# A change to a kernel

A Trainium2 kernel in raw Bass. Each change is traced through the code before it is run; then its result is given, and at the end why.

## The inputs

From the reference program:

~~~python
kernel_name = 'mk_vit_tower_postln_d2_tok_img1024_r4_203a34'
~~~

The reference program's inputs, by name, type and shape:

~~~text
x: float32 [4, 1, 512, 256]
L0_tok_w_qkv: float32 [768, 256]
L0_tok_b_qkv: float32 [768]
L0_tok_w_out: float32 [256, 256]
L0_tok_b_out: float32 [256]
L0_attn_wq: float32 [256, 256]
L0_attn_wk: float32 [256, 256]
L0_attn_wv: float32 [256, 256]
L0_attn_wg: float32 [256, 256]
L0_attn_wo: float32 [256, 256]
L0_ffn_router_weight: float32 [8, 256]
L0_ffn_router_bias: float32 [8]
L0_ffn_gate_up_proj: float32 [8, 256, 1024]
L0_ffn_gate_up_bias: float32 [8, 1024]
L0_ffn_down_proj: float32 [8, 512, 256]
L0_ffn_down_bias: float32 [8, 256]
L1_attn_Wq: float32 [256, 272]
L1_attn_bq: float32 [272]
L1_attn_Wk: float32 [256, 256]
L1_attn_bk: float32 [256]
L1_attn_Wv: float32 [256, 256]
L1_attn_bv: float32 [256]
L1_attn_Wo: float32 [256, 256]
L1_attn_bo: float32 [256]
L1_attn_qn_w: float32 [16]
L1_attn_kn_w: float32 [16]
L1_ffn_gate_w: float32 [8, 256]
L1_ffn_expert_bias: float32 [8]
L1_ffn_w_up: float32 [8, 352, 256]
L1_ffn_w_down: float32 [8, 256, 352]
L1_ffn_shared_w_up: float32 [352, 256]
L1_ffn_shared_w_down: float32 [256, 352]
~~~

## The kernel

This version passes the check below. Parts that the changes do not touch are left out, as marked.

~~~python
from contextlib import ExitStack
import numpy as np
import concourse.bass as bass
from concourse import mybir
F32 = mybir.dt.float32
BF16 = mybir.dt.bfloat16
I32 = mybir.dt.int32
U32 = mybir.dt.uint32
ALU = mybir.AluOpType
ACT = mybir.ActivationFunctionType
AX_X = mybir.AxisListType.X
P = 128
B = 4
S = 512
D = 256
H = 16
HD = D // H
KD = D // P
TT = S // P
NT = B * TT
HG = H // 4
Q_PART = (0, 0, 0, 1, 1, 2)
K_PART = (0, 1, 2, 0, 1, 0)
SK = HD * len(Q_PART)
E = 8
FI = 512
# ... lines 27 to 33 stand in the diff
RMS_EPS = 1e-6
class Chain:
    def __init__(self, eng, sem):
        self.eng, self.sem, self.n = eng, sem, 0
    def mark(self, ins):
        ins.then_inc(self.sem, 1)
# ... lines 40 to 55 left out
def attention_order(kind):
    softmax = kind != "ret"
    if kind == "tok":
        prepare = [(3, "qk", 0), (5, "qk", 2), (7, "qk", 1), (9, "qk", 3)]
    else:
        prepare = [(3, "turn_h", 0), (3, "turn_h", 1)] + [(4 + t, "rows", t) for t in range(TT)]
        if kind == "rms":
            prepare += [(5 + t, "square", t) for t in range(TT)] + [(8, "root", 0), (9, "norm", 0)]
        prepare += [(10 + i, "qk", f) for i, f in enumerate((0, 2, 1, 3))]
# ... lines 65 to 68 left out
    if kind != "tok":
# ... lines 70 to 73 left out
    items = [(what, 0, i) for _, what, i in prepare]
    if not softmax:
        items += [("values_in", 0, t) for t in range(TT)]
    for u in range(-lead, B * H):
# ... lines 78 to 80 left out
        if softmax and u + lead < B * H:
# ... lines 82 to 101 left out
        elif b + ahead < B:
            items += [(what, b + ahead, i) for at, what, i in prepare if at == h]
    items += [("values", B - 1, 2 * (HG - 1)), ("values", B - 1, 2 * HG - 1)]
    items += [(what, B - 2, i) for at, what, i in finish if at >= H]
    items += [(what, B - 1, i) for _, what, i in finish]
    return items
def attention(nc, kind, env, dram):
    tok, ret, rmsn = kind == "tok", kind == "ret", kind == "rms"
    softmax = not ret
    htok, ident = env["htok"], env["ident"]
    scratch = dram["scratch"]
    NW = {"tok": 768, "ret": 1024, "rms": 784}[kind]
    WV = NW - 512
    P_SLOTS = 6
    PCOLS = TT * S if softmax else TT * S - P * (1 + 2 + 3)
    order = attention_order(kind)
    ring_items = [x for x in order if x[0] in ("turn_h", "rows", "qk", "row_max", "turn_max", "values_in")]
    ring_at = {use: n for n, use in enumerate(ring_items)}
    out_uses = [x for x in order if x[0] in ("turn_o", "turn_back", "project_o", "turn_r", "route")]
    out_at = {use: n for n, use in enumerate(out_uses)}
# ... lines 122 to 126 left out
    with ExitStack() as ctx:
        def sb(name, shape, dt=F32):
            return ctx.enter_context(nc.sbuf_tensor(f"{kind}_{name}", shape, dt))
        def ps(name, shape, dt=F32):
            return ctx.enter_context(nc.psum_tensor(f"{kind}_{name}", shape, dt))
        sem = semaphores(nc, ctx, f"{kind}_")
        w_in = sb("w_in", [P, KD, NW])
        w_o = sb("w_o", [P, KD, D])
        loads = [(w_in[:, :, :], dram[f"{kind}_w_in"].rearrange("(k p) n -> p k n", p=P)),
                 (w_o[:, :, :], dram[f"{kind}_w_o"].rearrange("(k p) n -> p k n", p=P))]
        if softmax:
            bias_o = sb("bias_o", [P, D])
            loads.append((bias_o[:, :], dram[f"{kind}_b_o"].partition_broadcast(P)))
# ... lines 140 to 143 left out
        if tok:
            bias_qk = sb("bias_qk", [P, 4])
            bias_v = sb("bias_v", [P, D])
            loads += [(bias_qk[:, :], dram["tok_b_qk"]), (bias_v[:, :], dram["tok_b_v"].partition_broadcast(P))]
        if rmsn:
# ... lines 149 to 153 left out
            squares = sb("squares", [P, 2, S])
            gate = sb("gate", [P, 2, TT, H])
            graw = sb("graw", [P, H])
            loads += [(bias_in[:, :], dram["rms_b_in"].partition_broadcast(P)), (norm_w[:, :], dram["rms_norm_w"])]
        if ret:
# ... lines 159 to 161 left out
            gate = sb("gate", [P, 2, TT, D])
            xcos = sb("xcos", [P, S])
            xsin = sb("xsin", [P, S])
            loads += [(causal[:, :], dram["causal"]),
                      (cos[:, :, :, :].rearrange("p t a r -> p t (a r)"), dram["cos"].rearrange("(t p) r -> p t r", p=P)),
                      (sin[:, :, :, :].rearrange("p t a r -> p t (a r)"), dram["sin"].rearrange("(t p) r -> p t r", p=P))]
        if not tok:
            router = sb("router", [P, KD, E])
            loads.append((router[:, :, :], dram[f"{kind}_router"].rearrange("(k p) e -> p k e", p=P)))
# ... lines 171 to 174 left out
            rot = sb("rot", [P, TT, S])
        ht = sb("ht", [P, 2, KD, S])
        left = sb("left", [P, 2, S])
        parts = sb("parts", [P, 2, 3, S], BF16)
        qs = sb("qs", [SK + 3, 2, H, S], BF16)
        ks = sb("ks", [SK + 3, 2, H, S], BF16)
        v = sb("v", [P, TT, H, 32])
        prob = sb("prob", [P, P_SLOTS, PCOLS])
        ot = sb("ot", [P, HG, S])
        otok = sb("otok", [P, TT, D])
        ot2 = sb("ot2", [P, KD, S])
        ring = ps("ring", [P, 2, S])
        score = ps("score", [P, 2, 2, S])
        valps = ps("valps", [P, S])
        outps = ps("outps", [P, S])
# ... lines 190 to 251 left out
        block = ctx.enter_context(nc.Block())
        @block.sync
        def _(sp):
            for dst, src in loads:
                sp.dma_start(dst, src).then_inc(weights_in, 16)
            for hook in env.get(f"{kind}_dmas", ()):
                hook(sp)
            def load_x(b):
                if b >= 2:
                    sp.wait_ge(ring_filled, ring_at["values_in", b - 2, TT - 1] + 1)
                sp.dma_start(ht[:, b % 2, :, :],
                             dram["x"].rearrange("(k p) n -> p k n", p=P)[:, :, b * S:(b + 1) * S]).then_inc(x_in[b % 2], 16)
            def save_parts(b, f):
                n = nth["split", b, f]
                heads = slice(8 * (f % 2), 8 * (f % 2) + 8)
                sp.wait_ge(parts_ready, n + 1)
                for g, part in enumerate(K_PART if f // 2 else Q_PART):
                    sp.dma_start(scratch[b, f // 2, HD * g:HD * g + HD, heads, :].rearrange("d h n -> h d n"),
                                 parts[:, n % 2, part, :]).then_inc(parts_saved[n % 2], 16)
            def stack(b, f):
                n = nth["split", b, f]
                heads = slice(8 * (f % 2), 8 * (f % 2) + 8)
                sp.wait_ge(parts_saved[n % 2], 96 * (n // 2 + 1))
                if b >= 2:
                    sp.wait_ge(score_filled, 2 * (H * (b - 2) + 8 * (f % 2) + 8))
                sp.dma_start((ks if f // 2 else qs)[0:SK, b % 2, heads, :].rearrange("p h n -> p (h n)"),
                             scratch[b, f // 2, :, heads, :].rearrange("p h n -> p (h n)")
                             ).then_inc(stacked[2 * (b % 2) + f % 2], 16)
            def max_rows(b, i):
                sp.wait_ge(mparts_ready, 2 * b + i + 1)
                for j in range(3):
                    sp.dma_start(qs[SK + j:SK + j + 1, b % 2, 8 * i:8 * i + 8, :].rearrange("o h (t q) -> o (h t) q", q=P),
                                 mparts[:, j, :]).then_inc(maxrows_in[i], 16)
            late = []
            for what, b, i in order:
# ... lines 287 to 289 left out
                if what == "values_in" and tok and i == TT - 1 and b + 2 < B:
# ... lines 291 to 308 left out
        @block.gpsimd
        def _(pool):
# ... lines 311 to 317 left out
            for what, b, i in order:
# ... lines 319 to 346 left out
                if what == "values_in" and rmsn:
                    pool.wait_ge(gexp_ready, n + 1)
                    pool.tensor_scalar(gate[:, b % 2, i, :], gate[:, b % 2, i, :], 1.0, None,
                                       ALU.add).then_inc(gate_ready, 1)
                if what == "deviation":
                    t = TT * b
                    pool.wait_ge(stats_ready, t + TT)
                    chain.mark(pool.tensor_scalar(rstd[:, t:t + TT], mv[:, t:t + TT, 1], 1.0, LN_EPS,
                                                  ALU.mult, ALU.add))
# ... lines 356 to 358 left out
        @block.tensor
        def _(pe):
# ... lines 361 to 417 left out
            def scores(b, i):
# ... lines 419 to 439 left out
                else:
                    if hh:
                        pe.wait_ge(prob_ready, hh)
                    for j, (kt, qt, nq, at) in enumerate(OFF):
# ... lines 444 to 446 left out
            def values(b, i):
# ... lines 448 to 458 left out
                if softmax:
                    blocks = [(kt, 0, TT, S * kt) for kt in (2 * piece, 2 * piece + 1)]
                else:
                    off = [(kt, qt, nq, S + S * (j // 2) + at) for j, (kt, qt, nq, at) in enumerate(OFF)]
                    blocks = [off[0], DIAG[0], off[2]] if piece == 0 else [off[1]] + DIAG[1:]
                for n, (kt, qt, nq, at) in enumerate(blocks):
# ... lines 465 to 515 left out
        @block.scalar
        def _(act):
            act.wait_ge(weights_in, 16 * len(loads))
            for what, b, i in order:
# ... lines 520 to 526 left out
                if what == "square":
# ... lines 528 to 575 left out
                if what == "values_in" and ret:
# ... lines 577 to 584 left out
                    act.activation(gate[:, b % 2, i, :], src[:, D:2 * D], ACT.Silu).then_inc(gate_ready, 1)
                if what == "values_in" and rmsn:
# ... lines 587 to 589 left out
                    act.activation(gate[:, b % 2, i, :], graw[:, :], ACT.Exp, scale=-1.0).then_inc(gexp_ready, 1)
# ... lines 591 to 597 left out
        def _(dve):
# ... lines 599 to 604 left out
            for what, b, i in order:
                n = nth[what, b, i]
                if what == "rows":
# ... lines 608 to 613 left out
                    else:
# ... lines 615 to 619 left out
                        dve.tensor_tensor(quad(xsin[:, :]), quad(src), both(sin[:, i, :, :]),
                                          ALU.mult).then_inc(rows_ready, 1)
# ... lines 622 to 627 left out
                if what == "norm":
# ... lines 629 to 631 left out
                    for t in range(TT):
                        r = spread(rms[:, 1, t, :].rearrange("p (a o) -> p a o", o=1), [P, 32, HD])
                        dve.tensor_tensor(heads(rot[:, t, :]), heads(rot[:, t, :]), r, ALU.mult).then_inc(rot_ready, 1)
                if what == "qk":
# ... lines 636 to 643 left out
                    elif rmsn:
                        dve.scalar_tensor_tensor(out=left[:, n % 2, :], in0=src, scalar=norm_w[:, i // 2:i // 2 + 1],
                                                 in1=part0, op0=ALU.mult, op1=ALU.subtract).then_inc(left_ready, 1)
# ... lines 647 to 652 left out
                if what == "turn_max":
# ... lines 654 to 657 left out
                    dve.tensor_scalar(negm[:, 0, :], src[0:H * TT // 2, 0:P], -1.0, None, ALU.mult).then_inc(negm_ready, 1)
# ... lines 659 to 670 left out
                if what == "scores" and ret and i % 2 == 0:
# ... lines 672 to 676 left out
                    dve.tensor_tensor(prob[:, hh % P_SLOTS, 0:S].rearrange("p (t n) -> p t n", n=P),
                                      score[:, 0, 0, :].rearrange("p (t n) -> p t n", n=P),
                                      spread(causal[:, :].rearrange("p (t n) -> p t n", t=1), [P, TT, P]),
                                      ALU.mult).then_inc(prob_diag, 1)
                if what == "turn_o":
# ... lines 682 to 685 left out
                    if ret:
                        dve.wait_ge(gate_ready, n + 1)
                        dve.tensor_tensor(heads(otok[:, i, :]), o[:, :, 0:HD], heads(gate[:, b % 2, i, :]),
                                          ALU.mult).then_inc(otok_ready, 1)
                        continue
                    r = rden[:, i, :]
                    if rmsn:
                        dve.wait_ge(gate_ready, n + 1)
                        chain.mark(dve.tensor_tensor(r, o[:, :, HD], gate[:, b % 2, i, :], ALU.mult))
# ... lines 695 to 699 left out
                    dve.tensor_tensor(heads(otok[:, i, :]), o[:, :, 0:HD],
                                      spread(r.rearrange("p (h o) -> p h o", o=1), [P, H, HD]),
                                      ALU.mult).then_inc(otok_ready, 1)
# ... lines 703 to 722 left out
                if what == "layernorm":
                    t = TT * b
                    dve.wait_ge(rstd_ready, b + 1)
                    for n in range(t, t + TT):
                        dve.tensor_scalar(htok[:, n, :], htok[:, n, :], mv[:, n, 0:1], rstd[:, n:n + 1],
                                          ALU.subtract, ALU.mult).then_inc(normed, 1)
# ... lines 729 to 732 left out
def moe(nc, layer, env, dram):
    first = layer == 0
    htok, ident = env["htok"], env["ident"]
    rows_in, rows_out = dram[f"slots{layer}"], dram[f"results{layer}"]
    XT = F32 if first else BF16
    with ExitStack() as outer:
        def sbo(name, shape, dt=F32):
            return outer.enter_context(nc.sbuf_tensor(f"m{layer}_{name}", shape, dt))
# ... lines 741 to 751 left out
        with ExitStack() as ctx:
            def sb(name, shape, dt=F32):
                return ctx.enter_context(nc.sbuf_tensor(f"r{layer}_{name}", shape, dt))
            def ps(name, shape, dt=F32):
                return ctx.enter_context(nc.psum_tensor(f"r{layer}_{name}", shape, dt))
            sem = semaphores(nc, ctx, f"r{layer}_")
            rb = sb("rb", [P, E])
            iota = sb("iota", [P, NS])
            before = sb("before", [P, P])
# ... lines 761 to 784 left out
            places = ps("places", [P, S])
            counts = ps("counts", [P, S])[:, 0:E]
            sofar = sb("sofar", [P, 2, NT, E])
            loads = [(rb[:, :], dram[f"r{layer}_b"].partition_broadcast(P)),
                     (iota[:, :], dram["iota"].partition_broadcast(P)),
                     (before[:, :], dram["before"]),
                     (upto[:, :, :].rearrange("p a b -> p (a b)"), dram["upto"].partition_broadcast(P))]
            if first:
                late = [(w_gu[:, :, e, :], dram["m0_w_gu"][e].rearrange("(k p) n -> p k n", p=P)) for e in range(E)]
                late += [(w_dn[:, :, e, :], dram["m0_w_dn"][e].rearrange("(k p) n -> p k n", p=P)) for e in range(E)]
                late += [(b_gu[:, e, :], dram["m0_b_gu"][e].partition_broadcast(P)) for e in range(E)]
                late += [(b_dn[:, e, :], dram["m0_b_dn"][e].partition_broadcast(P)) for e in range(E)]
            else:
                hT = sb("hT", [P, KD, NT * P])
                turned = ps("turned", [P, 2, S])
# ... lines 800 to 802 left out
                hid = sb("hid", [P, 2, HIDP // P, S])
                scaled = sb("scaled", [P, NT, 2, D], BF16)
                shup = ps("shup", [P, 2, S])
                shdn = ps("shdn", [P, 2, S])
                late = [(s_up[:, :, :], dram["s_up"].rearrange("(k p) n -> p k n", p=P)),
                        (s_dn[:, :, :], dram["s_dn"].rearrange("(k p) n -> p k n", p=P))]
# ... lines 809 to 829 left out
            HC = HIDP // P
            block = ctx.enter_context(nc.Block())
            @block.sync
            def _(sp):
                for dst, src in loads:
                    sp.dma_start(dst, src).then_inc(loaded, 16)
                for dst, src in late:
                    sp.dma_start(dst, src).then_inc(weights_in, 16)
                if not first:
                    for i in range(2 * E):
                        e, up = i // 2, i % 2 == 0
                        if i >= 2:
                            sp.wait_ge(cast_done, i - 1)
                        n = KD * HIDP if up else HC * D
                        src = dram["m1_w_up" if up else "m1_w_dn"][e].rearrange("(k p) n -> p k n", p=P)
                        sp.dma_start(raw[:, i % 2, 0:n].rearrange("p (k n) -> p k n", k=KD if up else HC),
                                     src).then_inc(raw_in[i % 2], 16)
                else:
                    sp.wait_ge(weights_in, 16 * len(late))
            @block.tensor
            def _(pe):
# ... lines 851 to 859 left out
                def shared_up(b):
# ... lines 861 to 863 left out
                    for c in range(HC):
# ... lines 865 to 867 left out
                        for k in range(KD):
                            mm = pe.matmul(shup[:, u % 2, :], s_up[:, k, P * c:P * c + P],
                                           hT[:, k, S * b:S * b + S], start=(k == 0), stop=(k == KD - 1))
# ... lines 871 to 896 left out
                if not first:
                    for b in range(B):
                        if b + 1 < B:
                            shared_up(b + 1)
                        if b + 2 < B:
                            turn(b + 2)
                        shared_down(b)
            @block.scalar
            def _(act):
# ... lines 906 to 910 left out
                if not first:
                    def take(u):
                        act.wait_ge(turned_filled, u + 1)
                        b, k = u // KD, u % KD
                        act.activation(hT[:, k, S * b:S * b + S], turned[:, u % 2, :], ACT.Copy).then_inc(ht_ready, 1)
                    def cast(i):
                        e, up = i // 2, i % 2 == 0
                        n = KD * HIDP if up else HC * D
                        act.wait_ge(raw_in[i % 2], 16 * (i // 2 + 1))
                        dst = (w_up if up else w_dn)[:, e, :, :].rearrange("p k n -> p (k n)")
                        act.activation(dst, raw[:, i % 2, 0:n], ACT.Copy).then_inc(cast_done, 1)
                    def relu(b):
                        for c in range(HC):
                            act.wait_ge(up_filled, HC * b + c + 1)
                            if b >= 2 and c == 0:
                                act.wait_ge(dn_filled, 2 * (b - 1))
                            act.activation(hid[:, b % 2, c, :], shup[:, (HC * b + c) % 2, :],
                                           ACT.Relu).then_inc(relu_ready, 1)
                    take(0)
                    take(1)
                    for b in range(B):
                        relu(b)
                        if b + 1 < B:
# ... lines 934 to 937 left out
            @block.gpsimd
            def _(pool):
                pool.memset(ones[:, :], 1.0).then_inc(ones_set, 1)
                pool.wait_ge(slots_ready, 1)
                pool.wait_ge(*env["slots_cleared"][layer])
                for n in range(NT):
                    if not first:
                        pool.wait_ge(scaled_ready, n + 1)
                    for k in range(2):
                        src = htok[:, n, :] if first else scaled[:, n, k, :]
                        pool.indirect_dma_start(rows_in, bass.IndirectOffsetOnAxis(ap=slot[:, n, k:k + 1], axis=0),
                                                src, None).then_inc(sent, 16)
                pool.wait_ge(sent, 16 * 2 * NT)
            @block.vector
            def _(dve):
# ... lines 953 to 961 left out
                if first:
# ... lines 963 to 969 left out
                    then(dve.tensor_tensor(score[:, :, :], score[:, :, :], over_experts(total[:, :]), ALU.mult))
# ... lines 971 to 990 left out
                step, at = 1, 0
                while step < NT:
                    dve.tensor_copy(sofar[:, 1 - at, 0:step, :], sofar[:, at, 0:step, :])
                    then(dve.tensor_tensor(sofar[:, 1 - at, step:NT, :], sofar[:, at, step:NT, :],
                                           sofar[:, at, 0:NT - step, :], ALU.add))
                    step, at = 2 * step, 1 - at
                dve.tensor_copy(sofar[:, 1, :, :], sofar[:, 0, :, :]).then_inc(sofar_ready, 1)
                for k in range(2):
                    chain.mark(dve.tensor_tensor(prod[:, k, :, :], pick[:, k, :, :], score[:, :, :], ALU.mult))
# ... lines 1000 to 1007 left out
                then(dve.tensor_tensor(tri[:, :, :], upto[:, :, :],
                                       spread(tiles[:, :].rearrange("p (a b) -> p a b", a=1), [P, E, E]), ALU.mult))
                then(dve.tensor_reduce(upto_e[:, :], tri[:, :, :], AX_X, ALU.add))
                then(dve.tensor_tensor(base[:, :], upto_e[:, :], tiles[:, :], ALU.subtract))
                then(dve.tensor_scalar(base[:, :], base[:, :], float(P), None, ALU.mult))
                then(dve.tensor_tensor(place[:, :, :], places[:, 0:NT * E].rearrange("p (n e) -> p n e", e=E),
                                       over_tiles(base[:, :]), ALU.add))
                for k in range(2):
                    chain.mark(dve.tensor_tensor(prod[:, k, :, :], pick[:, k, :, :], place[:, :, :], ALU.mult))
# ... lines 1017 to 1021 left out
                if not first:
                    def square(b):
                        for u in range(HC * b, HC * b + HC):
                            dve.wait_ge(relu_ready, u + 1)
                            x = hid[:, b % 2, u % HC, :]
                            dve.tensor_tensor(x, x, x, ALU.mult).then_inc(hid_ready, 1)
                    def scale(n):
                        dve.tensor_scalar(scaled[:, n, 0, :], htok[:, n, :], weight[:, n, 0:1], None, ALU.mult)
                        dve.tensor_scalar(scaled[:, n, 1, :], htok[:, n, :], weight[:, n, 1:2], None,
                                          ALU.mult).then_inc(scaled_ready, 1)
# ... lines 1032 to 1038 left out
                    square(0)
# ... lines 1040 to 1044 left out
                if not first:
                    for b in range(B):
                        if b + 1 < B:
                            square(b + 1)
# ... lines 1049 to 1054 left out
        with ExitStack() as ctx:
            def sb(name, shape, dt=F32):
                return ctx.enter_context(nc.sbuf_tensor(f"t{layer}_{name}", shape, dt))
            def ps(name, shape, dt=F32):
                return ctx.enter_context(nc.psum_tensor(f"t{layer}_{name}", shape, dt))
            sem = semaphores(nc, ctx, f"t{layer}_")
# ... lines 1061 to 1063 left out
        with ExitStack() as ctx:
            def sb(name, shape, dt=F32):
                return ctx.enter_context(nc.sbuf_tensor(f"c{layer}_{name}", shape, dt))
            sem = semaphores(nc, ctx, f"c{layer}_")
# ... lines 1068 to 1081 left out
            block = ctx.enter_context(nc.Block())
            @block.gpsimd
            def _(pool):
                pool.memset(eps[:, :], LN_EPS).then_inc(eps_set, 1)
                for n in range(NT):
                    for k in range(2):
                        pool.indirect_dma_start(got[:, n, k, :], None, rows_out,
                                                bass.IndirectOffsetOnAxis(ap=slot[:, n, k:k + 1], axis=0)
                                                ).then_inc(fetched[n // GRP], 16)
            @block.scalar
            def _(act):
                act.wait_ge(eps_set, 1)
                for g in range(NT // GRP):
                    act.wait_ge(stats_ready, GRP * (g + 1))
                    act.activation(root[:, GRP * g:GRP * g + GRP], mv[:, GRP * g:GRP * g + GRP, 1], ACT.Sqrt,
                                   bias=eps[:, 0:1]).then_inc(root_ready, 1)
            @block.vector
            def _(dve):
                chain = Chain(dve, dve_step)
                def normalise(g):
                    dve.wait_ge(root_ready, g + 1)
                    chain.mark(dve.reciprocal(rstd[:, GRP * g:GRP * g + GRP], root[:, GRP * g:GRP * g + GRP]))
                    chain.wait()
                    for n in range(GRP * g, GRP * g + GRP):
                        dve.tensor_scalar(htok[:, n, :], htok[:, n, :], mv[:, n, 0:1], rstd[:, n:n + 1],
                                          ALU.subtract, ALU.mult).then_inc(normed, 1)
                for n in range(NT):
                    if n % GRP == 0:
                        dve.wait_ge(fetched[n // GRP], 16 * 2 * GRP)
                    y = htok[:, n, :]
                    for k in range(2):
                        if first:
                            chain.mark(dve.scalar_tensor_tensor(out=y, in0=got[:, n, k, :],
                                                                scalar=weight[:, n, k:k + 1], in1=y,
                                                                op0=ALU.mult, op1=ALU.add))
                        else:
                            chain.mark(dve.tensor_tensor(y, y, got[:, n, k, :], ALU.add))
                        chain.wait()
                    chain.mark(dve.bn_stats(stats[:, :], y))
                    chain.wait()
                    dve.bn_aggr(mv[:, n, :], stats[:, :]).then_inc(stats_ready, 1)
                    dve.wait_ge(stats_ready, n + 1)
                    if n % GRP == GRP - 1:
                        normalise(n // GRP)
            if not first:
                @block.sync
                def _(sp):
                    out = dram["out"].rearrange("(t p) d -> p t d", p=P)
                    for n in range(0, NT, 4):
                        sp.wait_ge(normed, n + 4)
                        sp.dma_start(out[:, n:n + 4, :], htok[:, n:n + 4, :]).then_inc(stored, 16)
                    sp.wait_ge(stored, 16 * (NT // 4))
def in_steps(eng, first, last, step, unroll=2):
    turns = (last - first) // unroll
    if turns > 1:
        with eng.Fori(0, turns) as i:
            for d in range(unroll):
                step(i * unroll + (first + d), (first + d) % unroll)
    else:
        turns = 0
    for j in range(first + unroll * turns, last):
        step(j, j % unroll)
def tiles_first(nc, env, sb, ps, sem, ctx, t):
# ... lines 1145 to 1173 left out
    y_filled = sem("y_filled")
    y_ready = sem("y_ready")
    y_saved = [sem(f"y_saved{i}") for i in range(2)]
    block = ctx.enter_context(nc.Block())
    def of_expert(eng, j):
        return eng.value_load(expert[0:1, bass.ds(j, 1)], min_val=0, max_val=E - 1)
    @block.sync
    def _(sp):
        def rows(ap, j):
            return ap[bass.ds(j * P, P), :]
        def load(j, q):
            sp.dma_start(xin[:, q, :], rows(t["rows_in"], j)).then_inc(x_in[q], 16)
        def step(j, q):
            sp.wait_ge(x_turned, j - 1)
# ... lines 1188 to 1196 stand in the diff
            pe.wait_ge(x_in[q], 8 * (j - q) + 16)
            if not early:
                pe.wait_ge(xT_ready, j)
            for k in range(KD):
                mm = pe.transpose(x_ps[:, k, :], xin[:, q, P * k:P * k + P], ident[:, :])
            mm.then_inc(x_turned, 1)
        def gate(j, q, early=False):
            e = of_expert(pe, j)
            pe.wait_ge(xT_ready, j + 1)
            if not early:
                pe.wait_ge(g_ready, j - 1)
            for k in range(KD):
                mm = pe.matmul(g_ps[:, q, :], xT[:, q, k, :],
                               t["w_gu"][:, k, bass.ds(e, 1), 0:FI].rearrange("p o n -> p (o n)"),
                               start=(k == 0), stop=(k == KD - 1))
            mm.then_inc(g_filled, 1)
            return e
        def up(j, q, e, early=False):
            if not early:
                pe.wait_ge(u_ready, j - 1)
            for k in range(KD):
                mm = pe.matmul(u_ps[:, q, :], xT[:, q, k, :],
                               t["w_gu"][:, k, bass.ds(e, 1), FI:2 * FI].rearrange("p o n -> p (o n)"),
                               start=(k == 0), stop=(k == KD - 1))
            mm.then_inc(u_filled, 1)
        def turn_a(j, q, early=False):
            pe.wait_ge(a_ready, j + 1)
            if not early:
                pe.wait_ge(aT_ready, j)
            for k in range(KF):
                mm = pe.transpose(a_ps[:, k, :], act_t[:, q, P * k:P * k + P], ident[:, :])
            mm.then_inc(a_turned, 1)
        def down(j, q, early=False):
            e = of_expert(pe, j)
            pe.wait_ge(aT_ready, j + 1)
            if not early:
                pe.wait_ge(y_ready, j)
            for k in range(KF):
                mm = pe.matmul(y_ps[:, 0:D], aT[:, q, k, :],
                               t["w_dn"][:, k, bass.ds(e, 1), :].rearrange("p o n -> p (o n)"),
                               start=(k == 0), stop=(k == KF - 1))
# ... lines 1238 to 1268 stand in the diff
            act.wait_ge(x_turned, j + 1)
            act.activation(xT[:, q, :, :], x_ps[:, 0:KD, :], ACT.Copy).then_inc(xT_ready, 1)
        def sigmoid(j, q):
            act.wait_ge(g_min, j + 1)
            act.activation(sig[:, q, :], g[:, q, :], ACT.Sigmoid, scale=1.702).then_inc(sig_ready, 1)
        def take_a(j, q):
            act.wait_ge(a_turned, j + 1)
            act.activation(aT[:, q, :, :], a_ps[:, :, :], ACT.Copy).then_inc(aT_ready, 1)
        def save(j, q):
# ... lines 1278 to 1308 stand in the diff
            e = of_expert(dve, j)
            dve.wait_ge(g_filled, j + 1)
            dve.tensor_tensor(g[:, q, :], g_ps[:, q, :],
                              t["b_gu"][:, bass.ds(e, 1), 0:FI].rearrange("p o n -> p (o n)"),
                              ALU.add).then_inc(g_ready, 1)
            dve.wait_ge(g_ready, j + 1)
            dve.tensor_scalar(g[:, q, :], g[:, q, :], LIMIT, None, ALU.min).then_inc(g_min, 1)
            dve.wait_ge(u_filled, j + 1)
            dve.tensor_tensor(u[:, q, :], u_ps[:, q, :],
                              t["b_gu"][:, bass.ds(e, 1), FI:2 * FI].rearrange("p o n -> p (o n)"),
                              ALU.add).then_inc(u_ready, 1)
            dve.wait_ge(u_ready, j + 1)
            dve.tensor_scalar(u[:, q, :], u[:, q, :], LIMIT, -LIMIT, ALU.min, ALU.max).then_inc(u_clip, 1)
            dve.wait_ge(u_clip, j + 1)
            dve.wait_ge(glu_ready, j + 1)
            if not early:
                dve.wait_ge(a_turned, j - 1)
            dve.scalar_tensor_tensor(out=act_t[:, q, :], in0=u[:, q, :], scalar=1.0, in1=sig[:, q, :],
                                     op0=ALU.add, op1=ALU.mult).then_inc(a_ready, 1)
        def result(j, q, early=False):
            e = of_expert(dve, j)
            dve.wait_ge(y_filled, j + 1)
            if not early:
                dve.wait_ge(y_saved[q], 8 * (j - q))
            dve.tensor_tensor(y[:, q, :], y_ps[:, 0:D],
                              t["b_dn"][:, bass.ds(e, 1), :].rearrange("p o n -> p (o n)"),
# ... lines 1335 to 1349 stand in the diff
    DEEP = 4
    xin = sb("xin", [P, DEEP, D], BF16)
    xT = sb("xT", [P, 2, KD, P], BF16)
    h = sb("h", [P, 2, HC, P], BF16)
    hsq = sb("hsq", [P, 2, HC, P], BF16)
    y = sb("y", [P, DEEP, D], BF16)
    x_ps = [ps(f"x_ps{i}", [P, 2 * S], BF16) for i in range(2)]
    h_ps = [ps(f"h_ps{i}", [P, 512]) for i in range(2)]
    y_ps = [ps(f"y_ps{i}", [P, 512]) for i in range(2)]
    x_in = [sem(f"x_in{i}") for i in range(DEEP)]
# ... lines 1360 to 1362 left out
    h_ready = sem("h_ready")
    hsq_ready = sem("hsq_ready")
    y_filled = sem("y_filled")
    y_ready = sem("y_ready")
    y_saved = [sem(f"y_saved{i}") for i in range(DEEP)]
    block = ctx.enter_context(nc.Block())
    @block.sync
    def _(sp):
        def rows(ap, j):
            return ap[bass.ds(j * P, P), :]
        def load(j, q):
            sp.dma_start(xin[:, q, :], rows(t["rows_in"], j)).then_inc(x_in[q], 16)
        def step(j, q):
            sp.wait_ge(x_turned, j - DEEP + 1)
# ... lines 1377 to 1385 stand in the diff
            pe.wait_ge(x_in[q], 16 // DEEP * (j - q) + 16)
            if not early:
                pe.wait_ge(xT_ready, j - 1)
            for k in range(KD):
                mm = pe.transpose(x_ps[q % 2][:, P * k:P * k + P], xin[:, q, P * k:P * k + P], ident[:, :])
            mm.then_inc(x_turned, 1)
        def up(j, q, early=False):
            e = pe.value_load(expert[0:1, bass.ds(j, 1)], min_val=0, max_val=E - 1)
            pe.wait_ge(xT_ready, j + 1)
            if not early:
                pe.wait_ge(h_ready, j - 1)
            for c in range(HC):
                for k in range(KD):
                    mm = pe.matmul(h_ps[q % 2][:, P * c:P * c + P],
                                   t["w_up"][:, bass.ds(e, 1), k, P * c:P * c + P].rearrange("p o n -> p (o n)"),
                                   xT[:, q % 2, k, :], start=(k == 0), stop=(k == KD - 1))
            mm.then_inc(h_filled, 1)
            return e
        def down(j, q, early=False):
            e = pe.value_load(expert[0:1, bass.ds(j, 1)], min_val=0, max_val=E - 1)
            pe.wait_ge(hsq_ready, j + 1)
            if not early:
                pe.wait_ge(y_ready, j - 1)
            for c in range(HC):
                mm = pe.matmul(y_ps[q % 2][:, 0:D], hsq[:, q % 2, c, :],
                               t["w_dn"][:, bass.ds(e, 1), c, :].rearrange("p o n -> p (o n)"),
                               start=(c == 0), stop=(c == HC - 1))
            mm.then_inc(y_filled, 1)
# ... lines 1414 to 1433 stand in the diff
            act.wait_ge(x_turned, j + 1)
            act.activation(xT[:, q % 2, :, :], x_ps[q % 2][:, 0:D].rearrange("p (k n) -> p k n", k=KD), ACT.Copy).then_inc(xT_ready, 1)
        def relu(j, q, early=False):
            act.wait_ge(h_filled, j + 1)
            if not early:
                act.wait_ge(hsq_ready, j - 1)
            act.activation(h[:, q % 2, :, :].rearrange("p c n -> p (c n)"), h_ps[q % 2][:, 0:HIDP],
                           ACT.Relu).then_inc(h_ready, 1)
        def save(j, q):
            act.wait_ge(y_ready, j + 1)
            act.dma_start(t["rows_out"][bass.ds(j * P, P), :], y[:, q, :]).then_inc(y_saved[q], 16)
# ... lines 1445 to 1480 stand in the diff
    gamma = 1.0 - 2.0 ** (-5.0 - np.arange(H))
    power = gamma[None, :] ** np.arange(S)[:, None]
    scale = np.concatenate([power, HD ** -0.5 / power], 1)
    return [(scale[:, :, None] * f(angle).astype(np.float32)[:, None, :]).astype(np.float32).reshape(S, 32 * 8)
            for f in (np.cos, np.sin)]
def vit_tower(nc, dram):
    with ExitStack() as ctx:
# ... lines 1488 to 1495 left out
        def clear_slots(sp):
            for layer, dt in ((0, F32), (1, BF16)):
                per = ZCOLS * (1 if layer == 0 else 2)
                flat = dram[f"slots{layer}"].rearrange("(p r) d -> p (r d)", p=P)
                src = zeros[:, :] if layer == 0 else zeros[:, :].bitcast(BF16)
                for c in range(NS * D // per):
                    sp.dma_start(flat[:, c * per:(c + 1) * per], src).then_inc(cleared[layer], 16)
        env = dict(htok=htok, logits=logits, ident=ident, ident_bf=ident_bf, ret_dmas=(clear_slots,),
                   slots_cleared=[(cleared[0], 16 * (NS * D // ZCOLS)), (cleared[1], 16 * (NS * D // (2 * ZCOLS)))])
        with nc.Block() as block:
            @block.sync
            def _(sp):
                sp.dma_start(ident[:, :], dram["ident"]).then_inc(tables_in, 16)
            @block.vector
            def _(dve):
                dve.memset(zeros[:, :], 0.0).then_inc(tables_cast, 1)
                dve.wait_ge(tables_in, 16)
                dve.tensor_copy(ident_bf[:, :], ident[:, :]).then_inc(tables_cast, 1)
        attention(nc, "tok", env, dram)
        attention(nc, "ret", env, dram)
        moe(nc, 0, env, dram)
        attention(nc, "rms", env, dram)
        moe(nc, 1, env, dram)
def kernel(**inputs):
# ... lines 1520 to 1531 left out
    arrays = {
        "x": I["x"].reshape(B * S, D).T,
# ... lines 1534 to 1565 left out
    nc = _bacc.Bacc("TRN2", target_bir_lowering=False, num_devices=1)
    arrays = {f"in_{k}": _np.ascontiguousarray(a) for k, a in arrays.items()}
    dram = {k[3:]: nc.dram_tensor(k, a.shape, _mybir.dt.from_np(a.dtype), kind="ExternalInput").ap()
            for k, a in arrays.items()}
    dram["out"] = nc.dram_tensor("out_0", (B * S, D), F32, kind="ExternalOutput").ap()
    dram["scratch"] = nc.dram_tensor("scratch", (B, 2, SK, H, S), BF16, kind="Internal").ap()
    for layer, dt in ((0, F32), (1, BF16)):
        dram[f"slots{layer}"] = nc.dram_tensor(f"slots{layer}", (NS * P, D), dt, kind="Internal").ap()
        dram[f"results{layer}"] = nc.dram_tensor(f"results{layer}", (NS * P, D), dt, kind="Internal").ap()
    vit_tower(nc, dram)
    r = _run(nc, [arrays], core_ids=[0])
    return r.results[0]["out_0"].reshape(B, S, D)
~~~

## The check

Each version is built for the chip and then run in the instruction-level simulator with its race detector on. The run must end, and the outputs must be finite and agree with the reference within bounds. A version can fail by a data race, a semaphore race, a deadlock, NaN or inf, wrong values, a read of memory that it has not written, or a refusal by the build. The simulator fills memory that was never written with NaN and refuses most reads of bytes that still belong to an earlier tile.

## Change 1, to the kernel above

~~~diff
--- before.py
+++ after.py
@@ -27,7 +27,8 @@
 LIMIT = 7.0
 HID = 352
 HIDP = 384
-NS = 40
+NU = (2 * B * S + E * (P - 1)) // P
+NS = NU + NU % 2
 LEAD = 10
 ZCOLS = 1280
 LN_EPS = 1e-5
@@ -1188,9 +1189,9 @@
             load(j, q)
         load(0, 0)
         load(1, 1)
-        in_steps(sp, 2, NS, step)
-        for s in y_saved:
-            sp.wait_ge(s, 16 * (NS // 2))
+        in_steps(sp, 2, NU, step)
+        for q, s in enumerate(y_saved):
+            sp.wait_ge(s, 16 * len(range(q, NU, 2)))
     @block.tensor
     def _(pe):
         def turn_x(j, q, early=False):
@@ -1238,31 +1239,34 @@
             mm.then_inc(y_filled, 1)
         def step(j, q):
             e = gate(j + 1, 1 - q)
-            down(j - 1, 1 - q)
+            down(j - 2, q)
             up(j + 1, 1 - q, e)
-            turn_a(j, q)
+            turn_a(j - 1, 1 - q)
             turn_x(j + 2, q)
         turn_x(0, 0, True)
         turn_x(1, 1)
-        up(0, 0, gate(0, 0, True), True)
-        e = gate(1, 1, True)
-        up(1, 1, e, True)
-        turn_a(0, 0, True)
+        for j in (0, 1):
+            e = gate(j, j, True)
+            up(j, j, e, True)
         turn_x(2, 0)
-        for j in (1, 2):
+        for j in (1, 2, 3):
             e = gate(j + 1, 1 - j % 2)
-            down(j - 1, 1 - j % 2, j == 1)
+            if j > 1:
+                down(j - 2, j % 2, j == 2)
             up(j + 1, 1 - j % 2, e)
-            turn_a(j, j % 2)
+            turn_a(j - 1, 1 - j % 2, j == 1)
             turn_x(j + 2, j % 2)
-        in_steps(pe, 3, NS - 2, step)
-        e = gate(NS - 1, 1)
-        down(NS - 3, 1)
-        up(NS - 1, 1, e)
-        turn_a(NS - 2, 0)
-        down(NS - 2, 0)
-        turn_a(NS - 1, 1)
-        down(NS - 1, 1)
+        in_steps(pe, 4, NU - 2, step)
+        last = NU - 2
+        e = gate(last + 1, 1 - last % 2)
+        down(last - 2, last % 2)
+        up(last + 1, 1 - last % 2, e)
+        turn_a(last - 1, 1 - last % 2)
+        down(last - 1, 1 - last % 2)
+        turn_a(last, last % 2)
+        down(last, last % 2)
+        turn_a(last + 1, 1 - last % 2)
+        down(last + 1, 1 - last % 2)
     @block.scalar
     def _(act):
         def take_x(j, q):
@@ -1278,31 +1282,33 @@
             act.wait_ge(y_ready, j + 1)
             act.dma_start(t["rows_out"][bass.ds(j * P, P), :], y[:, q, :]).then_inc(y_saved[q], 16)
         def step(j, q):
+            take_a(j - 2, q)
             sigmoid(j, q)
-            take_a(j - 1, 1 - q)
             take_x(j + 1, 1 - q)
-            save(j - 3, 1 - q)
+            save(j - 4, q)
         take_x(0, 0)
         take_x(1, 1)
         sigmoid(0, 0)
         sigmoid(1, 1)
-        take_a(0, 0)
         take_x(2, 0)
-        sigmoid(2, 0)
-        take_a(1, 1)
-        take_x(3, 1)
-        in_steps(act, 3, NS - 1, step)
-        sigmoid(NS - 1, 1)
-        take_a(NS - 2, 0)
-        take_a(NS - 1, 1)
-        for j in range(NS - 4, NS):
+        for j in (2, 3):
+            take_a(j - 2, j % 2)
+            sigmoid(j, j % 2)
+            take_x(j + 1, 1 - j % 2)
+        in_steps(act, 4, NU - 1, step)
+        last = NU - 1
+        take_a(last - 2, last % 2)
+        sigmoid(last, last % 2)
+        take_a(last - 1, 1 - last % 2)
+        take_a(last, last % 2)
+        for j in range(last - 4, NU):
             save(j, j % 2)
     @block.gpsimd
     def _(pool):
         def step(j, q):
             pool.wait_ge(sig_ready, j + 1)
             pool.tensor_tensor(sig[:, q, :], sig[:, q, :], g[:, q, :], ALU.mult).then_inc(glu_ready, 1)
-        in_steps(pool, 0, NS, step)
+        in_steps(pool, 0, NU, step)
     @block.vector
     def _(dve):
         def hidden(j, q, early=False):
@@ -1335,15 +1341,16 @@
                               ALU.add).then_inc(y_ready, 1)
         def step(j, q):
             hidden(j, q)
-            result(j - 2, q)
+            result(j - 3, 1 - q)
         hidden(0, 0, True)
         hidden(1, 1, True)
-        for j in (2, 3):
+        hidden(2, 0)
+        for j in (3, 4):
             hidden(j, j % 2)
-            result(j - 2, j % 2, True)
-        in_steps(dve, 4, NS, step)
-        result(NS - 2, 0)
-        result(NS - 1, 1)
+            result(j - 3, 1 - j % 2, True)
+        in_steps(dve, 5, NU, step)
+        for j in range(NU - 3, NU):
+            result(j, j % 2)
 def tiles_second(nc, env, sb, ps, sem, ctx, t):
     expert, ident = t["expert"], env["ident_bf"]
     HC = HIDP // P
@@ -1377,9 +1384,9 @@
             load(j, q)
         for j in range(DEEP):
             load(j, j)
-        in_steps(sp, DEEP, NS, step, DEEP)
-        for s in y_saved:
-            sp.wait_ge(s, 16 * (NS // DEEP))
+        in_steps(sp, DEEP, NU, step, DEEP)
+        for q, s in enumerate(y_saved):
+            sp.wait_ge(s, 16 * len(range(q, NU, DEEP)))
     @block.tensor
     def _(pe):
         def turn_x(j, q, early=False):
@@ -1414,20 +1421,20 @@
         def step(j, q):
             turn_x(j + 2, (q + 2) % DEEP)
             up(j + 1, (q + 1) % DEEP)
-            down(j, q)
+            down(j - 1, (q - 1) % DEEP)
         turn_x(0, 0, True)
         turn_x(1, 1, True)
         up(0, 0, True)
         turn_x(2, 2)
         up(1, 1, True)
-        down(0, 0, True)
-        turn_x(3, 3)
-        up(2, 2)
-        down(1, 1, True)
-        in_steps(pe, 2, NS - 2, step, DEEP)
-        up(NS - 1, DEEP - 1)
-        down(NS - 2, DEEP - 2)
-        down(NS - 1, DEEP - 1)
+        for j in (1, 2):
+            turn_x(j + 2, (j + 2) % DEEP)
+            up(j + 1, j + 1)
+            down(j - 1, j - 1, True)
+        in_steps(pe, 3, NU - 2, step, DEEP)
+        up(NU - 1, (NU - 1) % DEEP)
+        for j in range(NU - 3, NU):
+            down(j, j % DEEP)
     @block.scalar
     def _(act):
         def take_x(j, q):
@@ -1445,36 +1452,41 @@
         def step(j, q):
             take_x(j, q)
             relu(j - 1, (q - 1) % DEEP)
-            save(j - 3, (q - 3) % DEEP)
+            save(j - 4, q)
         take_x(0, 0)
         take_x(1, 1)
         relu(0, 0, True)
         take_x(2, 2)
         relu(1, 1, True)
-        in_steps(act, 3, NS, step, DEEP)
-        relu(NS - 1, DEEP - 1)
-        for j in range(NS - 3, NS):
+        take_x(3, 3)
+        relu(2, 2)
+        in_steps(act, 4, NU, step, DEEP)
+        relu(NU - 1, (NU - 1) % DEEP)
+        for j in range(NU - 4, NU):
             save(j, j % DEEP)
-    @block.gpsimd
-    def _(pool):
-        def square(j, q, early=False):
-            pool.wait_ge(h_ready, j + 1)
-            if not early:
-                pool.wait_ge(y_filled, j - 1)
-            pool.tensor_tensor(hsq[:, q % 2, :, :], h[:, q % 2, :, :], h[:, q % 2, :, :], ALU.mult).then_inc(hsq_ready, 1)
-        square(0, 0, True)
-        square(1, 1, True)
-        in_steps(pool, 2, NS, square, DEEP)
     @block.vector
     def _(dve):
+        def square(j, q, early=False):
+            dve.wait_ge(h_ready, j + 1)
+            if not early:
+                dve.wait_ge(y_filled, j - 1)
+            x = h[:, q % 2, :, :]
+            dve.tensor_tensor(hsq[:, q % 2, :, :], x, x, ALU.mult).then_inc(hsq_ready, 1)
         def result(j, q, early=False):
             dve.wait_ge(y_filled, j + 1)
             if not early:
                 dve.wait_ge(y_saved[q], 16 // DEEP * (j - q))
             dve.tensor_copy(y[:, q, :], y_ps[q % 2][:, 0:D]).then_inc(y_ready, 1)
-        for j in range(DEEP):
-            result(j, j, True)
-        in_steps(dve, DEEP, NS, result, DEEP)
+        def step(j, q):
+            square(j, q)
+            result(j - 2, (q - 2) % DEEP)
+        for j in range(DEEP + 2):
+            square(j, j % DEEP, j < 2)
+            if j >= 2:
+                result(j - 2, j - 2, True)
+        in_steps(dve, DEEP + 2, NU, step, DEEP)
+        for j in (NU - 2, NU - 1):
+            result(j, j % DEEP)
 def rope_tables():
     inv = (1.0 / np.float32(10000.0) ** (np.arange(0, HD, 2, dtype=np.float32) / np.float32(HD))).astype(np.float32)
     angle = np.arange(S, dtype=np.float32)[:, None] * inv[None, :]
~~~

### Trace

1. The diff, in its order.
 - Constants: `NS = 40` becomes `NU` and `NS = NU + NU % 2`.
 - tiles_first, sync: the load loop ends at NU and the final `y_saved` counts are per slot.
 - tiles_first, tensor: `down` and `turn_a` move one tile later (a_ps, aT, y_ps).
 - tiles_first, scalar: `take_a` handles j-2 and `save` j-4. Pool runs to NU.
 - tiles_first, vector: `result` handles j-3.
 - tiles_second, sync: the bounds change. Tensor: `down(j - 1)`. Scalar: `save(j - 4, q)` with a longer prologue.
 - tiles_second: the gpsimd block is removed. `square` moves to vector (h, hsq), interleaved with `result(j - 2)`.

2. Constants. 2·4·512 = 4096, 8·127 = 1016, and 5112 // 128 = 39, so NU = 39 and NS = 40. Are 39 tiles enough? The eight experts together hold 4096 rows, and each rounds up by at most 127 rows. The padded total is a multiple of 128 not above 5112, so at most 4992 = 39·128. Slot tile 39 is never a scatter or gather target. `rows_out` tile 39 stays unwritten, but the combine reads only rows named by `slot`. NS keeps its value, so clear_slots and the shapes are unchanged.

3. Trips, tiles_first.
 - Sync: 37 // 2 = 18 turns cover j = 2..37, and the remainder is step(38, 0). The final waits are 16·20 and 16·19, matching 20 even and 19 odd saves.
 - Tensor: the loop from 4 to 37 has 16 turns, j = 4..35, then step(36, 0). This ends with gate(37), down(34), up(37), turn_a(35), turn_x(38). With last = 37 come gate(38,0), down(35,1), up(38,0), turn_a(36,0), down(36), turn_a(37,1), down(37), turn_a(38,0), down(38). Each tile occurs once.
 - Scalar: 4..37 is 17 turns, with take_a up to 35, take_x up to 38 and saves 0..33. The tail has take_a 36, sigmoid 38, take_a 37 and 38, saves 34..38.
 - Pool: 19 turns plus step(38, 0).
 - Vector: 5..38 is 17 turns, with results 2..35, then 36..38. Slot check: step(5, 1) calls result(2, 0).

4. Can `take_a(j)` overwrite aT[q] while down(j-2) reads it? It waits only `a_turned, j + 1`. turn_a(j) is issued in tensor step j+1, after that step's down(j-1), hence after down(j-2). The Trainium skill's TensorE page says matmuls start and complete in program order, so the increment covers that read. Prologue: turn_a(2) follows down(1) and down(0). Tail: turn_a(38) follows down(37). Ordered everywhere.

5. xT has the same shape of question: `take_x(j)` waits `x_turned, j + 1` and up(j-2) reads the slot. turn_x(2) comes after up(0) and up(1), turn_x(3) after up(2), and in the loop turn_x(j) follows up(j-1). The one x_ps is held by `xT_ready, j`. The one a_ps is held by `aT_ready, j`, absent only for tile 0. The one y_ps is held by `y_ready, j`, absent only for down(0). g_ps and u_ps alternate on `j - 1`, so only tiles 0 and 1 may be early, and they are.

6. act_t: hidden(2, 0) is not early and waits a_turned >= 1, which is turn_a(0), its slot's last reader. sig and g: hidden(j-2) waits glu_ready j-1 before its last operation, and g_min(j) follows it, so Pool and scalar are finished with slot q. y: result(j) waits y_saved[q] >= 8·(j-q); for j = 2 that is 16, save(0), and for j = 38 it is 304 = 16·19, the saves of 0..36. save(j) comes only after result(j), so two saves on one semaphore never overlap.

7. Does the longer lag make a cycle? Start: hidden(2) wants turn_a(0), in tensor trip 1 behind gate(2) and up(2), which need xT_ready 3, g_ready 1 and u_ready 1. take_x(2) precedes take_a(0) on scalar, so these arrive. gate(3) needs take_x(3), behind take_a(0) and sigmoid(2), both satisfiable. down(1) needs y_ready 1, from result(0) after hidden(3); that needs up(3) and a_turned 2, both from trip 2.
 Middle, J: gate(J+1) needs take_x(J+1), behind take_a(J-2), sigmoid(J) and the previous save(J-5). Those need turn_a(J-2) and gate(J) from step J-1, and result(J-5) from older work. down(J-2) needs y_ready J-2, from result(J-3) after hidden(J); this needs up(J), turn_a(J-2) and down(J-3), all from step J-1. The tail alternates turn_a and down while scalar holds take_a in order. Every wait points backwards.

8. Trips, tiles_second.
 - Sync: 8 turns cover 4..35, then 36, 37, 38. Saves per slot are 10, 10, 10, 9, as `len(range(q, NU, DEEP))` gives.
 - Tensor: 3..34, then 35, 36; the last has turn_x(38), up(37), down(35), then up(38, 2) and downs 36..38.
 - Scalar: 4..35, then 36..38, with relus to 37 and saves to 34, then relu(38) and saves 35..38.
 - Vector: prologue squares 0..5 and results 0..3. The loop is 6..37 with q = (6+d) % 4, which is j % 4, then step(38, 2) and results 37, 38.

9. The new vector `square`. Reader and writer waits went with the removed block: `h_ready, j + 1` and `y_filled, j - 1`. Both reappear. The first covers relu's write of h, the second down(j-2)'s read of hsq; only tiles 0 and 1 skip it. relu(j) waits hsq_ready >= j-1, so h is free, and relu(2, 2) waits for 1. Legality: both inputs are the same bf16 SBUF view, so start quadrants agree, and an elementwise product is ordinary VectorE work. h and hsq are 2·3·128 bf16 per partition, unchanged.

10. xT in this layer: turn_x(j) follows up(j-2) (turn_x(2) after up(0), turn_x(3) after up(1), turn_x(4) after up(2)), so take_x is safe. The pairs x_ps, h_ps and y_ps are held by counts j-1 on xT_ready, h_ready and y_ready. Only tiles 0 and 1 are early.

11. Does vector serve both sides without blocking? square(2) needs relu(2) and down(0); down(0) needs square(0) and sits behind up(2), which needs h_ready 1. Middle: down(J-1) needs square(J-1), which follows result(J-4) and needs relu(J-1) and y_filled J-2. down(J-3) was issued in step J-2, and relu(J-1) needs up(J-1) from the same step. take_x(J+1) follows save(J-4), needing result(J-4), whose down(J-4) is in step J-3. result(6) waits y_saved[2] >= 16, save(2) in scalar step 6, which needs nothing of result(6). It flows.

12. Weighing. No fault was found in counts, slots, ordering or coverage. The riskiest access is scalar's write of aT[q] against down(j-2), closed by tensor order and `act.wait_ge(a_turned, j + 1)`. Next is vector's write of hsq, closed by `dve.wait_ge(y_filled, j - 1)`. The routing lines left out are assumed only to round each expert up to whole tiles. The forecast is a pass.

Verdict before the run: it passes the check (chance of passing: 90 in 100).

### Result

The version deadlocked.

~~~text
DeadlockException: Deadlock detected!
simulate(): machine quiescent with 6 timeline(s) still parked — deadlock:
  Core 0: ACT waits for PE, PE waits for DVE, DVE waits for ACT.
  The program has branches, so an instruction said to be still to come may never run.
  Core 0: ACT is stuck at I-7097 (Activation, kernel.py:1280): t0_a_turned (Sem117) is 38 and must be >= 39. PE I-6975 (Matmult, kernel.py:1228) would add 1, but comes 12 instructions after I-13860, where PE is stuck.
  Core 0: PE is stuck at I-13860 (FusedRegOps, just before kernel.py:1236): t0_y_ready (Sem120) is 36 and must be >= 37. DVE I-7480 (TensorTensor, kernel.py:1339) would add 1, but comes 1 instruction after I-13907, where DVE is stuck; 2 more instructions would add to it.
  Core 0: DVE is stuck at I-13907 (FusedRegOps, just before kernel.py:1339): t0_y_saved0 (Sem121) is 272 and must be >= 288. ACT I-7099 (DMACopy, kernel.py:1283) would add 16, but comes 1 instruction after I-7097, where ACT is stuck; 2 more instructions would add to it.
  Core 0: PL is stuck at I-7537 (EventSemaphore, just before kernel.py:51): barrier_Pool_Activation_PE_DVE_SP_gather (Sem96) is 0 and must be >= 4. ACT I-7528 (Drain, just after kernel.py:1283) would add 1, but comes 7 instructions after I-7097, where ACT is stuck; 47 more instructions would add to it.
  Core 0: SP is stuck at I-6177 (EventSemaphore, just after kernel.py:1186): t0_y_saved0 (Sem121) is 272 and must be >= 320. ACT I-7099 (DMACopy, kernel.py:1283) would add 16, but comes 1 instruction after I-7097, where ACT is stuck; 2 more instructions would add to it.
~~~

## Trying a fix

The message shows a ring in `tiles_first`. ACT stands in take_a(38), needing `a_turned` 39. turn_a(38) lies behind down(37), where PE needs `y_ready` 37, which result(36) gives. DVE stands in result(36), whose `dve.wait_ge(y_saved[q], 8 * (j - q))` asks 288 = 16·18, the even saves 0..34. The loop saves only up to 33, so the count is 272; save(34) stands in `for j in range(last - 4, NU)`, after `take_a(last, last % 2)`. Step 7 passed over this DVE wait in the tail. The change moved turn_a(38) behind down(37) but kept all tail saves after take_a(38). A repair has to issue save(34) before take_a(38). After `sigmoid(last, last % 2)` it keeps the order of `step`. In `tiles_second`, result(38) needs only saves through 34, all in the loop.

~~~diff
--- before.py
+++ after.py
@@ -1300,7 +1300,8 @@
         take_a(last - 2, last % 2)
         sigmoid(last, last % 2)
+        save(last - 4, last % 2)
         take_a(last - 1, 1 - last % 2)
         take_a(last, last % 2)
-        for j in range(last - 4, NU):
+        for j in range(last - 3, NU):
             save(j, j % 2)
     @block.gpsimd
~~~

save(34) needs result(34), fed by down(34) in the tensor loop and preceded on vector by hidden(37), so it waits on nothing of take_a(36) or later. Then result(36), down(37), turn_a(38) and take_a(38) follow. result(37) needs save(35) and result(38) save(36); both come after take_a(38) without a ring. Slot counts stay 20 and 19. The remaining risk is a fault in `tiles_second`, which this run never reached. Chance of passing: 88 in 100.

The patched version passed the check.

The run confirms that save(34) before `take_a(last, last % 2)` cures the deadlock, and that `tiles_second` runs through; the patched version was not run on a chip. "The change moved turn_a(38) behind down(37)" is false: the passing kernel already ran `down(NS - 3, 1)` before `turn_a(NS - 2, 0)`. The change delayed the saves. "A repair has to issue save(34) before take_a(38)" is too strict: by the printed waits, issuing turn_a(38) before down(37) would break the ring too, though that order was not run. Nothing of the change is given up; the save could also stand after `take_a(last - 1, 1 - last % 2)`.

## Why change 1 failed

An engine cannot reach a save placed behind its own blocked wait. The Trainium skill's hang page lists unsatisfiable semaphore waits as a hang cause, so a chip would hang too. Before the change the loop's `save(j - 3, 1 - q)` ran up to j = 38: the last `turn_a(39)` needed `result(37)`, hence `save(35)`, which the loop had already issued. The longer lag of the saves took that margin away; the loop end fell by one together with the tile count, and so did the save that the last `turn_a` needs, from 35 to 34.

The trace in hindsight. Step 7 went wrong with "Every wait points backwards." The tail was declared sound without following `y_saved`.

The needed numbers were already on the page: "saves 0..33" in step 3, "turn_a(38) follows down(37)" in step 4 and the `8·(j-q)` rule in step 6. Step 6 evaluated that rule only at j = 2 and j = 38, and used it for slot safety, not for progress. Putting j = 36 into it would have closed the loop.

Step 12 repeated the error with "No fault was found in counts, slots, ordering". The counts in steps 3 and 8 hold on recounting, and the patched version passes with the second layer unchanged.

To carry over. When a software pipeline's store is moved one trip later, follow each epilogue wait through every engine, including the buffer-free semaphore, and check that the store it needs is issued before any wait of the storing engine that itself depends on that store.
